# Group-normalised residual bottleneck with pixel-distance gate and three convolutions

A Trainium2 kernel in raw Bass, and a series of changes to it. Each change is traced through the code, then its result is given.

Samples are handled in pairs held in a four-slot `x_ring`, and each engine runs its own instruction stream, ordered only by explicit semaphores. For each sample the kernel normalises by groups, forms a Gram matrix over the 196 pixels in `gram_ps` and `corner_ps`, turns it into damped distances in `d0` and `d1`, and derives a gate whose product with the normalised sample is added back into the ring. A second normalisation feeds three convolutions, each taken as three float32r products of high and low parts, with squares on scalar and affine steps on vector. The prologues prepare the first pairs, and `step` then overlaps the convolutions of pair t with the preparation of pairs t+1 to t+3. On scalar, vector, gpsimd and sync the body runs through `steps`, while tensor peels `step(0)` itself.

## The inputs

The reference program's inputs, by name, type and shape:

~~~text
x: float32 [128, 1024, 14, 14]
L1_conv_w1: float32 [256, 1024, 1, 1]
L1_conv_w2: float32 [256, 256, 3, 3]
L1_conv_w3: float32 [1024, 256, 1, 1]
L1_conv_g1: float32 [256]
L1_conv_b1: float32 [256]
L1_conv_m1: float32 [256]
L1_conv_v1: float32 [256]
L1_conv_g2: float32 [256]
L1_conv_b2: float32 [256]
L1_conv_m2: float32 [256]
L1_conv_v2: float32 [256]
L1_conv_g3: float32 [1024]
L1_conv_b3: float32 [1024]
L1_conv_m3: float32 [1024]
L1_conv_v3: float32 [1024]
~~~

## The kernel

This version passes the check below. Parts that the changes do not touch are left out, as marked.

~~~python
from contextlib import ExitStack
import concourse.bass as bass
from concourse import mybir
F32 = mybir.dt.float32
F32R = mybir.dt.float32r
ALU = mybir.AluOpType
ACT = mybir.ActivationFunctionType
P = 128
SIDE = 14
S = SIDE * SIDE
C = 1024
CJ = C // P
MID = 256
MC = MID // P
ROW = CJ * S
S1 = S - P
PAD = SIDE + 2
TAPS = 9
SLOTS = 4
ZB = 4
BANKS = 4
GROUP_PARTS = 4
GN_EPS = 1e-5
BN_EPS = 1e-5
W1, W2, W3 = CJ * MID, MC * TAPS * MID, MC * C
W_EARLY = W1 + C
W_ALL = W1 + W2 + W3
W_MID = W_EARLY + 2 * ROW
BN_COLS = MC + MC + CJ
BN_LAST = 2 * MC
STAT_PIECES = 4
HALVES = (slice(0, CJ // 2), slice(CJ // 2, CJ))
CONSTS = S + S1 + P
def build(nc, x, weights, bn, identity, consts, out):
# ... lines 35 to 37 left out
    with ExitStack() as ctx:
        def sb(name, shape, dt=F32):
            return ctx.enter_context(nc.sbuf_tensor(name, shape, dt))
        def sem(name):
            return ctx.enter_context(nc.semaphore(name))
# ... lines 43 to 86 left out
        conv_ps = [ctx.enter_context(nc.psum_tensor(f"conv_ps{b}", [P, 512], F32)) for b in range(BANKS)]
        gram_ps = [ctx.enter_context(nc.psum_tensor(f"gram_ps{s}", [P, 512], F32)) for s in range(2)]
        corner_ps = ctx.enter_context(nc.psum_tensor("corner_ps", [P, 512], F32))
        stat_ps = ctx.enter_context(nc.psum_tensor("stat_ps", [P, 512], F32))
# ... lines 91 to 110 left out
        PRODUCTS = ((0, 0), (0, 1), (1, 0))
# ... lines 112 to 163 left out
        def valid(j):
            return not isinstance(j, int) or 0 <= j < pairs
        def after(eng, s, value):
            if not isinstance(value, int) or value > 0:
                eng.wait_ge(s, value)
        def steps(eng, step):
            def one(q, k):
                step(SLOTS * q + k, lambda o: (k + o) % SLOTS, lambda o: q + (k + o) // SLOTS)
            whole = pairs // SLOTS - 1
            if whole > 0:
                with eng.Fori(0, whole) as q:
                    for k in range(SLOTS):
                        one(q, k)
            for k in range(SLOTS):
                one(whole, k)
        block = ctx.enter_context(nc.Block())
        @block.sync
        def _(sp):
            def load(pair, slot, half):
                sp.dma_start(x_ring[:, slot, :, HALVES[half]].rearrange("p s j n -> p s (j n)"),
                             pair[:, :, HALVES[half].start * S:HALVES[half].stop * S]).then_inc(x_loaded[slot], 16)
# ... lines 185 to 188 left out
            sp.dma_start(eye_raw, identity).then_inc(eye_loaded, 16)
            sp.dma_start(w_raw[0], weights[:, w_cols[0]]).then_inc(weights_loaded[0], 16)
            for half in range(2):
                load(x_pairs[1], 1, half)
            for i in (1, 2):
                sp.dma_start(w_raw[i], weights[:, w_cols[i]]).then_inc(weights_loaded[i], 16)
            sp.wait_ge(w_lo_done[1], 1)
            for half in range(2):
                load(x_pairs[2], 2, half)
            sp.wait_ge(eye_done, 1)
            sp.wait_ge(w_lo_done[2], 1)
            def step(t, slot, visit):
                if valid(t + 3):
                    for half in range(2):
                        after(sp, stored[half][slot(3)], 16 * visit(3))
                        load(x_pairs[bass.ds(t + 3, 1)].rearrange("q p s n -> (q p) s n"), slot(3), half)
                for half in range(2):
                    for i in range(ZB):
                        sp.wait_ge(added[i], 2 * t + 1 + half)
                    sp.dma_start(out_pairs[bass.ds(t, 1)].rearrange("q p s n -> (q p) s n")[
                                     :, :, HALVES[half].start * S:HALVES[half].stop * S],
                                 x_ring[:, slot(0), :, HALVES[half]].rearrange("p s j n -> p s (j n)")
                                 ).then_inc(stored[half][slot(0)], 16)
            steps(sp, step)
            for half in range(2):
                for i in range(SLOTS):
                    sp.wait_ge(stored[half][i], 16 * (pairs // SLOTS))
        @block.gpsimd
        def _(pool):
            nc.gpsimd.memset(ones[:, :], 1.0)
            nc.gpsimd.memset(h1_hi[:, :, :, :, :].bitcast(F32), 0.0)
            nc.gpsimd.memset(h1_lo[:, :, :, :, :].bitcast(F32), 0.0).then_inc(fills_done, 1)
            def w_lo_of(i):
                pool.wait_ge(w_hi_done, i + 1)
                nc.gpsimd.tensor_tensor(w_lo[:, w_cols[i]], w_raw[i], w_hi[:, w_cols[i]].bitcast(F32), ALU.subtract
                                        ).then_inc(w_lo_done[i], 1)
            w_lo_of(0)
            pool.wait_ge(bn_chain, 9)
            def x1_and_u(b, slot):
                for s in range(2):
                    n = 2 * b + s
                    at = x_ring[:, slot, s]
                    if not (isinstance(b, int) and n == 1):
                        pool.wait_ge(f1_again, n + 1)
                        pool.wait_ge(m_done, n + 1)
                        nc.gpsimd.tensor_tensor(scratch[:, s], scratch[:, s],
                                                m_all[:, s].unsqueeze(1).to_broadcast([P, CJ, S]),
                                                ALU.mult).then_inc(m_f1, 1)
                    pool.wait_ge(m_f1, n + 1)
                    nc.gpsimd.tensor_tensor(at, scratch[:, s], at, ALU.add).then_inc(x1_done, 1)
                if isinstance(b, int) and b == 0:
                    w_lo_of(1)
                pool.wait_ge(affine_done[1], b + 1)
                after(pool, u_done, 2 * b)
                nc.gpsimd.tensor_tensor(u_scale, affine2[:, 0, :, 0], ones[:, 0:1].to_broadcast([P, 2]), ALU.add)
                nc.gpsimd.tensor_tensor(u_shift, affine2[:, 0, :, 1:2].to_broadcast([P, 2, CJ]),
                                        bn_shift[:, BN_LAST:].unsqueeze(1).to_broadcast([P, 2, CJ]), ALU.add
                                        ).then_inc(u_terms, 1)
                for s in range(2):
                    n = 2 * b + s
                    at = x_ring[:, slot, s]
                    pool.wait_ge(u_terms, b + 1)
                    pool.wait_ge(f2_full, n + 1)
                    pool.wait_ge(pieces_done[1], n + 1)
                    nc.gpsimd.tensor_tensor(u_gate[:, s:s + 1], u_scale[:, s:s + 1], ones[:, :], ALU.mult)
                    for c in range(CJ):
                        last = nc.gpsimd.tensor_scalar(at[:, c], at[:, c], u_scale[:, s:s + 1], u_shift[:, s, c:c + 1],
                                                       ALU.mult, ALU.add)
                    last.then_inc(u_done, 1)
            def step(t, slot, visit):
                if valid(t + 1):
                    x1_and_u(t + 1, slot(1))
            x1_and_u(0, 0)
            steps(pool, step)
        @block.scalar
        def _(act):
# ... lines 265 to 267 left out
            def w_hi_of(i):
                act.wait_ge(weights_loaded[i], 16)
                nc.scalar.activation(w_hi[:, w_cols[i]], w_raw[i], ACT.Copy).then_inc(w_hi_done, 1)
            def root_var(n, j):
                act.wait_ge(var_done[n], j + 1)
                nc.scalar.activation(std[n][:, :], var[n][:, :], ACT.Sqrt).then_inc(std_done[n], 1)
            def f1_of(j, s, slot):
                act.wait_ge(affine_done[0], j + 1)
                after(act, f2_lo, 2 * j + s - 3)
                nc.scalar.activation(f_full[:, s], x_ring[:, slot, s], ACT.Identity,
                                     bias=affine1[:, slot, s, 1:2], scale=affine1[:, slot, s, 0:1]
                                     ).then_inc(f1_full, 1)
            def f1_again_of(j, s, slot):
                if isinstance(j, int) and j == 0:
                    act.wait_ge(w_lo_done[0], 1)
                after(act, x1_done, 2 * j + s - 1)
                nc.scalar.activation(scratch[:, s], x_ring[:, slot, s], ACT.Identity,
                                     bias=affine1[:, slot, s, 1:2], scale=affine1[:, slot, s, 0:1]
                                     ).then_inc(f1_again, 1)
            def f1_hi_of(j, s):
                act.wait_ge(f1_full, 2 * j + s + 1)
                after(act, gram_done, 2 * j + s)
                nc.scalar.activation(fa[:, :, 0], f_full[:, s], ACT.Copy).then_inc(f1_hi, 1)
            def f2_of(j, s, slot):
                act.wait_ge(affine_done[1], j + 1)
                if valid(j + 1):
                    act.wait_ge(f1_lo, 2 * j + s + 3)
                nc.scalar.activation(f_full[:, s], x_ring[:, slot, s], ACT.Identity,
                                     bias=affine2[:, 0, s, 1:2], scale=affine2[:, 0, s, 0:1]
                                     ).then_inc(f2_full, 1)
            def f2_hi_of(j, s):
                act.wait_ge(f2_full, 2 * j + s + 1)
                after(act, filled[1], 3 * j - 2)
                nc.scalar.activation(fb_hi[:, s], f_full[:, s], ACT.Copy).then_inc(f2_hi, 1)
            def copy_hl(j, s):
                act.wait_ge(diag_chain, 2 * (2 * j + s) + 1)
                nc.scalar.activation(hl0[:, :], gram_ps[s][:, S:2 * S], ACT.Copy)
                nc.scalar.activation(hl1[:, :], corner_ps[0:S1, S1:S1 + S], ACT.Copy).then_inc(hl_copied, 1)
            def root_d(j, s):
                act.wait_ge(clamped, 2 * j + s + 1)
                nc.scalar.activation(d0[:, s], d0[:, s], ACT.Sqrt, bias=sq0[:, s:s + 1], scale=-1.0)
                nc.scalar.activation(d1[:, s], d1[:, s], ACT.Sqrt, bias=sq1[:, s:s + 1], scale=-1.0
                                     ).then_inc(rooted, 1)
            def m_of(j, s):
                act.wait_ge(m_spread, 2 * j + s + 1)
                after(act, m_f1, 2 * j + s - 1)
                nc.scalar.activation(m_all[:, s], gram_ps[s][:, 0:S], ACT.Copy).then_inc(m_done, 1)
            def square(t, layer, m):
                bank = 2 * layer + m
                if layer == 0:
                    act.wait_ge(added[m], 2 * t)
                act.wait_ge(filled[bank], 3 * t + 1)
                if layer == 0:
                    to = z[:, m].rearrange("p (n s) -> p s n", s=2)
                    y = conv_ps[bank][:, 0:2 * S].rearrange("p (s n) -> p s n", s=2)
                else:
                    to, y = z[:, m], conv_ps[bank][:, 0:2 * S]
                nc.scalar.activation(to, y, ACT.Square, bias=1.0).then_inc(squared[bank], 1)
            def h_hi_of(t, layer, m):
                act.wait_ge(h_affine[layer], 2 * t + m + 1)
                if layer == 0:
                    nc.scalar.activation(h1_hi[:, m, 1:1 + SIDE, 1:1 + SIDE, :],
                                         z[:, m].rearrange("p (h w s) -> p h w s", s=2, h=SIDE), ACT.Copy
                                         ).then_inc(h_hi[0], 1)
                else:
                    nc.scalar.activation(h2_hi[:, m], z[:, m], ACT.Copy).then_inc(h_hi[1], 1)
            def square_last(t, j):
                bank, buf = j % BANKS, (j + MC) % ZB
                act.wait_ge(filled[bank], 3 * t + 2 + j // BANKS)
                act.wait_ge(added[buf], 2 * t + j // ZB)
                nc.scalar.activation(z[:, buf].rearrange("p (s n) -> p s n", s=2),
                                     conv_ps[bank][:, 0:2 * S].rearrange("p (n s) -> p s n", s=2),
                                     ACT.Square, bias=1.0).then_inc(squared[bank], 1)
            def step(t, slot, visit):
                a, b, c, e = valid(t + 2), valid(t + 1), valid(t), valid(t + 3)
                if a:
                    f1_of(t + 2, 0, slot(2))
                    f1_hi_of(t + 2, 0)
                if c:
                    square(t, 0, 0)
                if b:
                    m_of(t + 1, 1)
                if c:
                    h_hi_of(t, 0, 0)
                if a:
                    f1_of(t + 2, 1, slot(2))
                if c:
                    square(t, 0, 1)
                    h_hi_of(t, 0, 1)
                if a:
                    f1_hi_of(t + 2, 1)
                    copy_hl(t + 2, 0)
                    f1_again_of(t + 2, 0, slot(2))
                    f1_again_of(t + 2, 1, slot(2))
                    root_d(t + 2, 0)
                if b:
                    root_var(1, t + 1)
                if c:
                    square(t, 1, 0)
                    h_hi_of(t, 1, 0)
                if b:
                    f2_of(t + 1, 0, slot(1))
                    f2_hi_of(t + 1, 0)
                    f2_of(t + 1, 1, slot(1))
                    f2_hi_of(t + 1, 1)
                if c:
                    square(t, 1, 1)
                    h_hi_of(t, 1, 1)
                if a:
                    m_of(t + 2, 0)
                    copy_hl(t + 2, 1)
                if c:
                    for j in range(0, 4):
                        square_last(t, j)
                if a:
                    root_d(t + 2, 1)
                if c:
                    for j in range(4, 7):
                        square_last(t, j)
                if e:
                    root_var(0, t + 3)
                if c:
                    square_last(t, 7)
            root_var(0, 0)
            f1_of(0, 0, 0)
            f1_hi_of(0, 0)
            f1_of(0, 1, 0)
            w_hi_of(0)
            f1_hi_of(0, 1)
            copy_hl(0, 0)
            root_d(0, 0)
            f1_again_of(0, 0, 0)
            f1_again_of(0, 1, 0)
            root_var(0, 1)
            w_hi_of(1)
            m_of(0, 0)
            copy_hl(0, 1)
            f1_of(1, 0, 1)
            root_d(0, 1)
            f1_hi_of(1, 0)
            f1_of(1, 1, 1)
            m_of(0, 1)
            w_hi_of(2)
            f1_hi_of(1, 1)
            copy_hl(1, 0)
            root_var(1, 0)
            f2_of(0, 0, 0)
            f2_hi_of(0, 0)
            root_d(1, 0)
            f2_of(0, 1, 0)
            f2_hi_of(0, 1)
            copy_hl(1, 1)
            f1_again_of(1, 0, 1)
            f1_again_of(1, 1, 1)
            m_of(1, 0)
            root_var(0, 2)
            root_d(1, 1)
            steps(act, step)
        @block.vector
        def _(dve):
            dve.wait_ge(bn_loaded, 16)
            nc.vector.tensor_scalar_add(bn_in[:, 3, :], bn_in[:, 3, :], BN_EPS).then_inc(bn_chain, 1)
            dve.wait_ge(eye_loaded, 16)
            nc.vector.tensor_copy(eye, eye_raw)
            nc.vector.tensor_scalar(eye_once_twice[:, 1], eye_raw, 2.0, None, ALU.mult).then_inc(eye_done, 1)
            dve.wait_ge(const_loaded, 16)
            def batchnorm():
                dve.wait_ge(bn_std_done, 1)
                nc.vector.reciprocal(bn_std[:, :], bn_std[:, :]).then_inc(bn_chain, 1)
                dve.wait_ge(bn_chain, 2)
                nc.vector.tensor_tensor(bn_scale[:, :], bn_in[:, 3, :], bn_std[:, :], ALU.mult).then_inc(bn_chain, 1)
                dve.wait_ge(bn_chain, 3)
                nc.vector.tensor_tensor(bn_scale[:, :], bn_scale[:, :], bn_std[:, :], ALU.mult).then_inc(bn_chain, 1)
# ... lines 441 to 449 left out
                dve.wait_ge(bn_chain, 8)
                nc.vector.tensor_tensor(bn_shift[:, :], bn_in[:, 1, :], bn_shift[:, :], ALU.subtract).then_inc(bn_chain, 1)
            def stat_pieces(n, j, s, slot):
                row = x_ring[:, slot, s].rearrange("p (a j) n -> p a (j n)", a=STAT_PIECES)
                for a in range(STAT_PIECES):
                    last = nc.vector.bn_stats(pieces[n][:, s, a, :], row[:, a])
                last.then_inc(pieces_done[n], 1)
            def moments_of(n, j):
                dve.wait_ge(pieces_done[n], 2 * j + 2)
                nc.vector.tensor_copy(mean_sq[n][:, 0:1], pieces[n][:, 1, 0, 0:1])
                for s in range(2):
                    last = nc.vector.bn_aggr(moments[n][:, s, :], pieces[n][:, s].rearrange("p a e -> p (a e)"))
                last.then_inc(moments_chain[n], 1)
                dve.wait_ge(moments_chain[n], 2 * j + 1)
                nc.vector.tensor_tensor(mean_sq[n][:, :], moments[n][:, :, 0], moments[n][:, :, 0], ALU.mult
                                        ).then_inc(moments_chain[n], 1)
                dve.wait_ge(moments_chain[n], 2 * j + 2)
                nc.vector.tensor_tensor(moments[n][:, :, 1], moments[n][:, :, 1], mean_sq[n][:, :], ALU.add
                                        ).then_inc(moments_done[n], 1)
            def group_var(n, j):
                dve.wait_ge(group_summed[n], j + 1)
                nc.vector.tensor_copy(group[n][:, :, :].rearrange("p s e -> p (s e)"), stat_ps[:, 4 * n:4 * n + 4]
                                      ).then_inc(var_chain[n], 1)
                dve.wait_ge(var_chain[n], 3 * j + 1)
                nc.vector.tensor_tensor(mean_sq[n][:, :], group[n][:, :, 0], group[n][:, :, 0], ALU.mult
                                        ).then_inc(var_chain[n], 1)
                dve.wait_ge(var_chain[n], 3 * j + 2)
                nc.vector.tensor_tensor(var[n][:, :], group[n][:, :, 1], mean_sq[n][:, :], ALU.subtract
                                        ).then_inc(var_chain[n], 1)
                dve.wait_ge(var_chain[n], 3 * j + 3)
                nc.vector.tensor_scalar(var[n][:, :], var[n][:, :], 0.0, GN_EPS, ALU.max, ALU.add
                                        ).then_inc(var_done[n], 1)
            def affine_of(n, j, to):
                dve.wait_ge(std_done[n], j + 1)
                nc.vector.reciprocal(rec[n][:, :], std[n][:, :]).then_inc(scale_chain[n], 1)
                dve.wait_ge(scale_chain[n], 5 * j + 1)
                nc.vector.tensor_tensor(mean_sq[n][:, :], var[n][:, :], rec[n][:, :], ALU.mult
                                        ).then_inc(scale_chain[n], 1)
                dve.wait_ge(scale_chain[n], 5 * j + 2)
                nc.vector.tensor_tensor(mean_sq[n][:, :], mean_sq[n][:, :], rec[n][:, :], ALU.mult
                                        ).then_inc(scale_chain[n], 1)
                dve.wait_ge(scale_chain[n], 5 * j + 3)
                nc.vector.tensor_scalar(mean_sq[n][:, :], mean_sq[n][:, :], -0.5, 1.5, ALU.mult, ALU.add
                                        ).then_inc(scale_chain[n], 1)
                dve.wait_ge(scale_chain[n], 5 * j + 4)
                nc.vector.tensor_tensor(to[:, :, 0], mean_sq[n][:, :], rec[n][:, :], ALU.mult
                                        ).then_inc(scale_chain[n], 1)
                dve.wait_ge(scale_chain[n], 5 * j + 5)
                nc.vector.scalar_tensor_tensor(to[:, :, 1], group[n][:, :, 0], -1.0, to[:, :, 0],
                                               ALU.mult, ALU.mult).then_inc(affine_done[n], 1)
            def w_lo_last():
                dve.wait_ge(w_hi_done, 3)
                nc.vector.tensor_tensor(w_lo[:, w_cols[2]], w_raw[2], w_hi[:, w_cols[2]].bitcast(F32), ALU.subtract
                                        ).then_inc(w_lo_done[2], 1)
            def f1_lo_of(j, s):
                dve.wait_ge(f1_hi, 2 * j + s + 1)
                nc.vector.tensor_tensor(fa[:, :, 1], f_full[:, s], fa[:, :, 0].bitcast(F32), ALU.subtract
                                        ).then_inc(f1_lo, 1)
            def f2_lo_of(j, s):
                dve.wait_ge(f2_hi, 2 * j + s + 1)
                nc.vector.tensor_tensor(fb_lo[:, s], f_full[:, s], fb_hi[:, s].bitcast(F32), ALU.subtract
                                        ).then_inc(f2_lo, 1)
            def diag_of(j, s):
                n = 2 * j + s
                dve.wait_ge(gram_done, n + 1)
                nc.vector.tensor_tensor_reduce(
                    out=d0[:, :, 0:P], in0=gram_ps[s][:, 0:2 * S].rearrange("p (a n) -> p a n", a=2)[:, :, 0:P],
                    in1=eye_once_twice[:, :, :].bitcast(F32),
                    scale=1.0, scalar=0.0, op0=ALU.mult, op1=ALU.add, accum_out=sq0[:, s:s + 1])
                nc.vector.tensor_tensor_reduce(
                    out=d1[:, :, :], in0=corner_ps[0:S1, 0:2 * S].rearrange("p (a n) -> p a n", a=2)[:, :, 0:S1],
                    in1=eye_once_twice[0:S1, :, 0:S1].bitcast(F32),
                    scale=1.0, scalar=0.0, op0=ALU.mult, op1=ALU.add, accum_out=sq1[:, s:s + 1]
                    ).then_inc(diag_chain, 1)
                dve.wait_ge(diag_chain, 2 * n + 1)
                nc.vector.tensor_scalar(pixel0[:, s, 0:1], sq0[:, s:s + 1], -0.5, None, ALU.mult)
                nc.vector.tensor_scalar(pixel1[:, s, 0:1], sq1[:, s:s + 1], -0.5, None, ALU.mult
                                        ).then_inc(diag_chain, 1)
                dve.wait_ge(diag_chain, 2 * n + 2)
                nc.vector.scalar_tensor_tensor(pixel0[:, s, 1:2], sq0[:, s:s + 1], -0.5,
                                               pixel0[:, s, 0:1].bitcast(F32), ALU.mult, ALU.subtract)
                nc.vector.scalar_tensor_tensor(pixel1[:, s, 1:2], sq1[:, s:s + 1], -0.5,
                                               pixel1[:, s, 0:1].bitcast(F32), ALU.mult, ALU.subtract
                                               ).then_inc(diag_done, 1)
            def clamp(j, s):
                n = 2 * j + s
                dve.wait_ge(hl_copied, n + 1)
                dve.wait_ge(rows_added, n + 1)
                nc.vector.tensor_tensor(d0[:, s], gram_ps[s][:, 0:S], hl0[:, :].bitcast(F32), ALU.add)
                nc.vector.tensor_tensor(d1[:, s], corner_ps[0:S1, 0:S1], hl1[:, P:S].bitcast(F32), ALU.add
                                        ).then_inc(clamp_chain, 1)
                dve.wait_ge(clamp_chain, n + 1)
                nc.vector.tensor_scalar(d0[:, s], d0[:, s], 2.0, sq0[:, s:s + 1], ALU.mult, ALU.min)
                nc.vector.tensor_scalar(d1[:, s], d1[:, s], 2.0, sq1[:, s:s + 1], ALU.mult, ALU.min
                                        ).then_inc(clamped, 1)
            def damp(j, s):
                dve.wait_ge(rooted, 2 * j + s + 1)
                nc.vector.tensor_tensor_reduce(out=d0[:, s], in0=d0[:, s], in1=dist0, scale=1.0, scalar=0.0,
                                               op0=ALU.mult, op1=ALU.add, accum_out=sum0[:, s:s + 1])
                nc.vector.tensor_tensor(d1[:, s], d1[:, s], dist1, ALU.mult).then_inc(damped, 1)
            def new_m(j, s):
                n = 2 * j + s
                dve.wait_ge(sums_done, n + 1)
                nc.vector.tensor_copy(sum1[:, s:s + 1], gram_ps[s][0:S1, S:S + 1])
                nc.vector.reciprocal(rec0[:, s:s + 1], sum0[:, s:s + 1]).then_inc(m_chain, 1)
                dve.wait_ge(m_chain, 3 * n + 1)
                nc.vector.reciprocal(rec1[:, s:s + 1], sum1[:, s:s + 1]).then_inc(m_chain, 1)
                dve.wait_ge(m_chain, 3 * n + 2)
                for to in (m0[:, s:s + 1], pixel0[:, s, 0:1]):
                    nc.vector.tensor_scalar(to, sum0[:, s:s + 1], 1.0 / S, rec0[:, s:s + 1], ALU.mult, ALU.mult)
                for to in (m1[:, s:s + 1], pixel1[:, s, 0:1]):
                    last = nc.vector.tensor_scalar(to, sum1[:, s:s + 1], 1.0 / S, rec1[:, s:s + 1],
                                                   ALU.mult, ALU.mult)
                last.then_inc(m_chain, 1)
                dve.wait_ge(m_chain, 3 * n + 3)
                nc.vector.tensor_tensor(pixel0[:, s, 1:2], m0[:, s:s + 1], pixel0[:, s, 0:1].bitcast(F32),
                                        ALU.subtract)
                nc.vector.tensor_tensor(pixel1[:, s, 1:2], m1[:, s:s + 1], pixel1[:, s, 0:1].bitcast(F32),
                                        ALU.subtract).then_inc(m_split, 1)
            def h_affine_of(t, layer, m):
                col = MC * layer + m
                dve.wait_ge(squared[2 * layer + m], 3 * t + 1)
                nc.vector.tensor_scalar(z[:, m], z[:, m], bn_scale[:, col:col + 1], bn_shift[:, col:col + 1],
                                        ALU.mult, ALU.add).then_inc(h_affine[layer], 1)
            def h_lo_of(t, layer, m):
                dve.wait_ge(h_hi[layer], 2 * t + m + 1)
                if layer == 0:
                    inner = (slice(None), m, slice(1, 1 + SIDE), slice(1, 1 + SIDE), slice(None))
                    nc.vector.tensor_tensor(h1_lo[inner], z[:, m].rearrange("p (h w s) -> p h w s", s=2, h=SIDE),
                                            h1_hi[inner].bitcast(F32), ALU.subtract).then_inc(h_lo[0], 1)
                else:
                    nc.vector.tensor_tensor(h2_lo[:, m], z[:, m], h2_hi[:, m].bitcast(F32), ALU.subtract
                                            ).then_inc(h_lo[1], 1)
            def add_last(t, j, slot):
                if j == 0:
                    dve.wait_ge(u_done, 2 * t + 2)
                dve.wait_ge(squared[j % BANKS], 3 * t + 2 + j // BANKS)
                at, buf = x_ring[:, slot, :, j], (j + MC) % ZB
                nc.vector.scalar_tensor_tensor(at, z[:, buf].rearrange("p (s n) -> p s n", s=2),
                                               bn_scale[:, BN_LAST + j:BN_LAST + j + 1], at,
                                               ALU.mult, ALU.add).then_inc(added[buf], 1)
            def step(t, slot, visit):
# ... lines 592 to 662 left out
                if e:
                    affine_of(0, t + 3, affine1[:, slot(3)])
            dve.wait_ge(x_loaded[0], 32)
            for s in range(2):
                stat_pieces(0, 0, s, 0)
            moments_of(0, 0)
            group_var(0, 0)
            affine_of(0, 0, affine1[:, 0])
            batchnorm()
            f1_lo_of(0, 0)
# ... lines 673 to 675 left out
            moments_of(0, 1)
            diag_of(0, 0)
            clamp(0, 0)
            f1_lo_of(0, 1)
            damp(0, 0)
            new_m(0, 0)
            group_var(0, 1)
            affine_of(0, 1, affine1[:, 1])
            diag_of(0, 1)
            clamp(0, 1)
            damp(0, 1)
            new_m(0, 1)
            dve.wait_ge(m_f1, 1)
            dve.wait_ge(f1_again, 2)
            dve.wait_ge(m_done, 2)
            nc.vector.tensor_tensor(scratch[:, 1], scratch[:, 1], m_all[:, 1].unsqueeze(1).to_broadcast([P, CJ, S]),
                                    ALU.mult).then_inc(m_f1, 1)
            f1_lo_of(1, 0)
            dve.wait_ge(x1_done, 1)
            stat_pieces(1, 0, 0, 0)
            dve.wait_ge(x1_done, 2)
            stat_pieces(1, 0, 1, 0)
            moments_of(1, 0)
            diag_of(1, 0)
            group_var(1, 0)
            affine_of(1, 0, affine2[:, 0])
            f1_lo_of(1, 1)
            clamp(1, 0)
            f2_lo_of(0, 0)
            damp(1, 0)
            f2_lo_of(0, 1)
            dve.wait_ge(sums_done, 3)
            diag_of(1, 1)
            w_lo_last()
            new_m(1, 0)
            dve.wait_ge(x_loaded[2], 32)
            for s in range(2):
                stat_pieces(0, 2, s, 2)
            moments_of(0, 2)
            group_var(0, 2)
            clamp(1, 1)
            affine_of(0, 2, affine1[:, 2])
            damp(1, 1)
            steps(dve, step)
        @block.tensor
        def _(pe):
            pe.wait_ge(fills_done, 1)
            pe.wait_ge(const_loaded, 16)
            pe.wait_ge(eye_done, 1)
            def gram(j, s):
                n = 2 * j + s
                after(pe, m_done, n - 1)
                pe.wait_ge(f1_lo, n + 1)
                for c in range(CJ):
                    nc.tensor.matmul(gram_ps[s][:, 0:2 * S], fa[:, c, 0, 0:P],
                                     fa[:, c].rearrange("p a n -> p (a n)"),
                                     start=c == 0, stop=False, skip_group_check=True)
                after(pe, clamped, n)
                for c in range(CJ):
                    last = nc.tensor.matmul(corner_ps[0:S1, 0:S1 + S], fa[:, c, 0, P:S],
                                            fa[:, c].rearrange("p a n -> p (a n)")[:, P:2 * S],
                                            start=c == 0, stop=False, skip_group_check=True)
                last.then_inc(gram_done, 1)
            def add_lh(s):
                nc.tensor.matmul(gram_ps[s][:, 0:P], hl0[:, 0:P], eye, start=False, stop=False,
                                 skip_group_check=True)
                nc.tensor.matmul(gram_ps[s][:, P:S], hl1[:, 0:P], eye[0:S1, 0:S1], start=False, stop=False,
                                 skip_group_check=True)
                nc.tensor.matmul(corner_ps[0:S1, 0:S1], hl1[:, P:S], eye[0:S1, 0:S1], start=False, stop=False,
                                 skip_group_check=True)
            def spread_pixels(s, other_rows, start):
                for i in range(2):
                    of0 = pixel0[:, s, i:i + 1].to_broadcast([P, P])
                    of1 = pixel1[:, s, i:i + 1].to_broadcast([S1, P])
                    nc.tensor.matmul(gram_ps[s][:, 0:P], of0, eye, start=start and i == 0, stop=False,
                                     skip_group_check=True)
                    last = nc.tensor.matmul(gram_ps[s][:, P:S], of1, eye[0:S1, 0:S1], start=False, stop=i == 1,
                                            skip_group_check=True)
                    if other_rows:
                        last = nc.tensor.matmul(corner_ps[0:S1, 0:S1], pixel1[:, s, i:i + 1].to_broadcast([S1, S1]),
                                                eye[0:S1, 0:S1], start=False, stop=i == 1, skip_group_check=True)
                return last
            def add_rows(j, s):
                pe.wait_ge(diag_done, 2 * j + s + 1)
                pe.wait_ge(hl_copied, 2 * j + s + 1)
                add_lh(s)
                spread_pixels(s, other_rows=True, start=False).then_inc(rows_added, 1)
            def sum_rows(j, s):
                pe.wait_ge(damped, 2 * j + s + 1)
                nc.tensor.matmul(gram_ps[s][0:S1, S:S + 1], d0[:, s, P:S], ones[:, :], start=True, stop=False)
                nc.tensor.matmul(gram_ps[s][0:S1, S:S + 1], d1[:, s], ones[0:S1, :], start=False, stop=True
                                 ).then_inc(sums_done, 1)
            def spread_m(j, s):
                pe.wait_ge(m_split, 2 * j + s + 1)
                spread_pixels(s, other_rows=False, start=True).then_inc(m_spread, 1)
            def sum_group(n, j):
                pe.wait_ge(moments_done[n], j + 1)
                if n == 1 and valid(j + 1):
                    after(pe, var_chain[0], 3 * j + 4)
                if n == 0:
                    after(pe, var_chain[1], 3 * j - 5)
                nc.tensor.matmul(stat_ps[:, 4 * n:4 * n + 4], group_mean,
                                 moments[n][:, :, :].rearrange("p s e -> p (s e)"),
                                 start=True, stop=True).then_inc(group_summed[n], 1)
            def conv1(t, m):
                if isinstance(t, int) and t == 0 and m == 0:
                    pe.wait_ge(w_lo_done[0], 1)
                if m == 0:
                    pe.wait_ge(f2_lo, 2 * t + 2)
                pe.wait_ge(squared[m], 3 * t)
                for j in range(CJ):
                    for i, (w, f) in enumerate(PRODUCTS):
                        last = nc.tensor.matmul(conv_ps[m][:, 0:2 * S], w1[w][:, j, m * P:(m + 1) * P],
                                                fb[f][:, :, j], start=(j == 0 and i == 0),
                                                stop=(j == CJ - 1 and i == 2))
                last.then_inc(filled[m], 1)
            def conv2(t, m, k, taps=(1, 0, 2)):
                bank = 2 + m
                if isinstance(t, int) and t == 0 and m == 0 and k == 0:
                    pe.wait_ge(w_lo_done[1], 1)
                    pe.wait_ge(w_lo_done[2], 1)
                if k == 0:
                    pe.wait_ge(squared[bank], 3 * t)
                if m == 0 and 1 in taps:
                    pe.wait_ge(h_lo[0], 2 * t + k + 1)
                for dy in taps:
                    top, bottom = max(1 - dy, 0), SIDE - max(dy - 1, 0)
                    for dx in (1, 0, 2):
# ... lines 804 to 806 left out
                        for i, (w, f) in enumerate(PRODUCTS):
                            last = nc.tensor.matmul(to, w2[w][:, k, 3 * dy + dx, m * P:(m + 1) * P],
                                                    h1[f][:, k, top + dy:bottom + dy, left + dx:right + dx, :]
                                                    .rearrange("p h w s -> p h (w s)"),
                                                    start=(k == 0 and dy == 1 and dx == 1 and i == 0),
                                                    stop=(k == MC - 1 and dy == 2 and dx == 2 and i == 2))
                if k == MC - 1 and 2 in taps:
                    last.then_inc(filled[bank], 1)
            def conv3(t, j, inputs=range(MC)):
                bank = j % BANKS
                if 0 in inputs:
                    pe.wait_ge(squared[bank], 3 * t + 1 + j // BANKS)
                for k in inputs:
                    if j == 0:
                        pe.wait_ge(h_lo[1], 2 * t + k + 1)
                    for i, (w, f) in enumerate(PRODUCTS):
                        last = nc.tensor.matmul(conv_ps[bank][:, 0:2 * S], w3[w][k][:, j], h2[f][:, k],
                                                start=(k == 0 and i == 0), stop=(k == MC - 1 and i == 2))
                if MC - 1 in inputs:
                    last.then_inc(filled[bank], 1)
            def step(t):
                a, b, c, e = valid(t + 2), valid(t + 1), valid(t), valid(t + 3)
                if c:
                    conv1(t, 0)
                if isinstance(t, int) and t == 0:
                    conv1(0, 1)
                    spread_m(1, 0)
                    sum_group(0, 2)
                    add_rows(1, 1)
                    sum_rows(1, 1)
                    spread_m(1, 1)
                else:
                    if b:
                        spread_m(t + 1, 1)
                    if c:
                        conv1(t, 1)
                if a:
                    gram(t + 2, 0)
                if c:
                    conv2(t, 0, 0)
                if a:
                    add_rows(t + 2, 0)
                if c:
                    conv2(t, 0, 1, taps=[1])
                if b:
                    sum_group(1, t + 1)
                if c:
                    conv2(t, 0, 1, taps=[0, 2])
                    conv2(t, 1, 0)
                if a:
                    sum_rows(t + 2, 0)
                if c:
                    conv2(t, 1, 1)
                if a:
                    spread_m(t + 2, 0)
                    gram(t + 2, 1)
                if c:
                    for k in range(MC):
                        for j in range(0, 2):
                            conv3(t, j, inputs=[k])
                if a:
                    add_rows(t + 2, 1)
                if c:
                    for j in range(2, 6):
                        conv3(t, j)
                if e:
                    sum_group(0, t + 3)
                if c:
                    for j in range(6, 8):
                        conv3(t, j)
                if a:
                    sum_rows(t + 2, 1)
            sum_group(0, 0)
            gram(0, 0)
            sum_group(0, 1)
            add_rows(0, 0)
            sum_rows(0, 0)
            gram(0, 1)
            spread_m(0, 0)
            add_rows(0, 1)
            sum_rows(0, 1)
            spread_m(0, 1)
            gram(1, 0)
            sum_group(1, 0)
            add_rows(1, 0)
            gram(1, 1)
            sum_rows(1, 0)
            step(0)
            if pairs > 4:
                with pe.Fori(1, pairs - 3) as t:
                    step(t)
            for t in range(max(pairs - 3, 0), pairs):
                step(t)
def constants():
    import numpy as np
    at = np.stack(np.meshgrid(np.arange(SIDE), np.arange(SIDE), indexing="ij")).reshape(2, -1)
    d2 = ((at[:, :, None] - at[:, None, :]) ** 2).sum(0).astype(np.float32)
    dist = np.exp(-d2 / np.float32(2.0 * (0.15 * SIDE) ** 2)).astype(np.float32)
    table = np.zeros((P, CONSTS), np.float32)
    table[:, 0:S] = dist[0:P]
    table[0:S1, S:S + S1] = dist[P:, P:]
    p = np.arange(P) // GROUP_PARTS
    table[:, S + S1:] = (p[:, None] == p[None, :]) / np.float32(GROUP_PARTS)
    return table
# ... lines 911 to 927 left out
def kernel(**inputs):
    import concourse.bacc as bacc
    from concourse.bass_utils import run_bass_kernel_spmd
    nc = bacc.Bacc("TRN2", target_bir_lowering=False, num_devices=1)
    arrays = laid_out(inputs)
    args = [nc.dram_tensor(n, v.shape, F32, kind="ExternalInput").ap() for n, v in arrays.items()]
    out = nc.dram_tensor("out", arrays["x"].shape, F32, kind="ExternalOutput").ap()
    build(nc, *args, out)
    r = run_bass_kernel_spmd(nc, [arrays], core_ids=[0])
    return r.results[0]["out"]
~~~

## The check

Each version is built for the chip and then run in the instruction-level simulator with its race detector on. The run must end, and the outputs must be finite and agree with the reference within bounds. A version can fail by a data race (a PSUM bank conflict among them), a semaphore race, a deadlock, NaN or inf, wrong values, a read of memory that it has not written, or a refusal by the build. The simulator fills memory that was never written with NaN and refuses most reads of bytes that still belong to an earlier tile.

## Change 1, to the kernel above

~~~diff
--- before.py
+++ after.py
@@ -341,7 +341,8 @@
             def step(t, slot, visit):
                 a, b, c, e = valid(t + 2), valid(t + 1), valid(t), valid(t + 3)
                 if a:
-                    f1_of(t + 2, 0, slot(2))
+                    if not (isinstance(t, int) and t == 0):
+                        f1_of(t + 2, 0, slot(2))
                     f1_hi_of(t + 2, 0)
                 if c:
                     square(t, 0, 0)
@@ -416,11 +417,12 @@
             root_d(1, 0)
             f2_of(0, 1, 0)
             f2_hi_of(0, 1)
-            copy_hl(1, 1)
             f1_again_of(1, 0, 1)
             f1_again_of(1, 1, 1)
+            root_var(0, 2)
+            f1_of(2, 0, 2)
+            copy_hl(1, 1)
             m_of(1, 0)
-            root_var(0, 2)
             root_d(1, 1)
             steps(act, step)
         @block.vector
@@ -704,17 +706,16 @@
             f2_lo_of(0, 0)
             damp(1, 0)
             f2_lo_of(0, 1)
-            dve.wait_ge(sums_done, 3)
-            diag_of(1, 1)
             w_lo_last()
-            new_m(1, 0)
             dve.wait_ge(x_loaded[2], 32)
             for s in range(2):
                 stat_pieces(0, 2, s, 2)
             moments_of(0, 2)
             group_var(0, 2)
+            new_m(1, 0)
+            affine_of(0, 2, affine1[:, 2])
+            diag_of(1, 1)
             clamp(1, 1)
-            affine_of(0, 2, affine1[:, 2])
             damp(1, 1)
             steps(dve, step)
         @block.tensor
@@ -727,8 +728,7 @@
                 after(pe, m_done, n - 1)
                 pe.wait_ge(f1_lo, n + 1)
                 for c in range(CJ):
-                    nc.tensor.matmul(gram_ps[s][:, 0:2 * S], fa[:, c, 0, 0:P],
-                                     fa[:, c].rearrange("p a n -> p (a n)"),
+                    nc.tensor.matmul(gram_ps[s][:, 0:2 * S], fa[:, c, 0, 0:P], fa[:, c].rearrange("p a n -> p (a n)"),
                                      start=c == 0, stop=False, skip_group_check=True)
                 after(pe, clamped, n)
                 for c in range(CJ):
@@ -774,8 +774,7 @@
                     after(pe, var_chain[0], 3 * j + 4)
                 if n == 0:
                     after(pe, var_chain[1], 3 * j - 5)
-                nc.tensor.matmul(stat_ps[:, 4 * n:4 * n + 4], group_mean,
-                                 moments[n][:, :, :].rearrange("p s e -> p (s e)"),
+                nc.tensor.matmul(stat_ps[:, 4 * n:4 * n + 4], group_mean, moments[n][:, :, :].rearrange("p s e -> p (s e)"),
                                  start=True, stop=True).then_inc(group_summed[n], 1)
             def conv1(t, m):
                 if isinstance(t, int) and t == 0 and m == 0:
@@ -829,9 +828,10 @@
                 if c:
                     conv1(t, 0)
                 if isinstance(t, int) and t == 0:
+                    sum_rows(1, 0)
+                    sum_group(0, 2)
                     conv1(0, 1)
                     spread_m(1, 0)
-                    sum_group(0, 2)
                     add_rows(1, 1)
                     sum_rows(1, 1)
                     spread_m(1, 1)
@@ -890,7 +890,6 @@
             sum_group(1, 0)
             add_rows(1, 0)
             gram(1, 1)
-            sum_rows(1, 0)
             step(0)
             if pairs > 4:
                 with pe.Fori(1, pairs - 3) as t:
~~~

The change issues `root_var(0, 2)` and `f1_of(2, 0, 2)` in the scalar prologue, guards `f1_of` in the scalar `step`, and reorders prologue work on vector and tensor around `new_m(1, 0)` and `sum_rows(1, 0)`. Two things are to be checked: whether `f1_of` runs exactly once per sample, keeping `f1_full` matched to its waits, and whether `sum_rows(1, 0)` finishes reading `d0` and `d1` before `diag_of(1, 1)` writes them.

The scalar body is traced by `steps`. With this kernel's 64 pairs `whole` is 15, and the body stands inside `Fori(0, whole)` with `t` equal to `SLOTS * q + k`, a loop expression. There `isinstance(t, int)` is false, so the guard still emits `f1_of(t + 2, 0, slot(2))`. At q = 0, k = 0 it writes `f_full[:, 0]` for pair 2 a second time.

The prologue's five `f1_of` calls have already brought `f1_full` to 5. `f1_hi_of(2, 0)` waits for 2 * 2 + 0 + 1 = 5, so it reads `f_full` without waiting for the sixth increment, which is the repeated write's. Queue order does not make a same-engine read-after-write safe, so this is a data race. The repeat stores equal values, but the count stays one ahead, leaving every later `f1_hi_of` one increment short on new values.

`new_m(1, 0)` waits for `sums_done` at 3, given by the last matmul of `sum_rows(1, 0)`, and stands before `diag_of(1, 1)`. That place holds.

Verdict: it fails with a data race.

Result: the version failed with a data race.

~~~text
RaceCondition: Single-core race (core 0)
READ(f_full) without proper synchronization with prior op WRITE(f_full) which is Activation instruction #45, but this READ is only synchronized with Activation instructions through #41.
Prior Instruction I-742 : ACT Activation wait:S[f2_lo]>=R[Activation_tmp_739] out=[dt.float32@f_full_set:[[3136, 128], [1, 1568]]] in=[dt.float32@x_ring_set+6272:[[12544, 128], [1, 1568]], dt.float32@affine1_set+9:[[16, 128], [1, 1]], dt.float32@affine1_set+8:[[16, 128], [1, 1]], 0] func=ActivationFunctionType.Identity  update:S[f1_full]++1
Current Instruction I-747 : ACT Activation wait:S[gram_done]>=R[Activation_tmp_737] out=[dt.float32r@fa_set:[[3136, 128], [392, 8], [1, 196]]] in=[dt.float32@f_full_set:[[3136, 128], [1, 1568]], 0, 1, 0] func=ActivationFunctionType.Copy  update:S[f1_hi]++1
~~~

## Change 2, to the kernel above

~~~diff
--- before.py
+++ after.py
@@ -704,10 +704,8 @@
             f2_lo_of(0, 0)
             damp(1, 0)
             f2_lo_of(0, 1)
-            dve.wait_ge(sums_done, 3)
             diag_of(1, 1)
             w_lo_last()
-            new_m(1, 0)
             dve.wait_ge(x_loaded[2], 32)
             for s in range(2):
                 stat_pieces(0, 2, s, 2)
~~~

The change removes the wait for `sums_done` at 3 and the call `new_m(1, 0)` from the vector prologue, leaving the other calls in order. Two things are to be checked: whether `sum_rows(1, 0)` finishes reading `d0` and `d1` before `diag_of(1, 1)` writes them, and whether `m_chain` and `m_split` still reach every value that later `new_m` and `spread_m` calls wait for.

On tensor, `sum_rows(1, 0)` follows `gram(1, 1)`. `diag_of(1, 1)` now opens on `gram_done` at 4, which `gram(1, 1)` gives before `sum_rows(1, 0)` is issued. The latest vector work behind that count is `after(pe, clamped, n)` with n = 3, which is `clamp(1, 0)`. `damp(1, 0)` comes later on vector and writes all of `d0[:, 0]`. `diag_of` uses `d0[:, :, 0:P]`, both samples, as scratch, so its first instruction overwrites columns 0 to 127 of `d0[:, 0]` with no wait covering the write by `damp`. This is a data race on `d0`. Its second instruction also overwrites `d1[:, 0]`, which `sum_rows(1, 0)` may still be reading on tensor. That conflict comes one instruction later.

Each `new_m` adds three to `m_chain` and one to `m_split`. The prologue now ends at 6 and 2. `spread_m(1, 0)` waits for `m_split` at 3, and a call with n = 3 would raise `m_chain` to 7 and wait for 10. This second fault would be a deadlock, but vector meets `diag_of(1, 1)` first.

Verdict: it fails with a data race.

Result: the version failed with a data race.

~~~text
RaceCondition: Single-core race (core 0)
WRITE(d0) without proper synchronization with prior op WRITE(d0) which is DVE instruction #147, but this WRITE is only synchronized with DVE instructions through #145.
Prior Instruction I-1775 : DVE TENSOR_TENSOR_REDUCE wait:S[rooted]>=3 out=[dt.float32@d0_set:[[392, 128], [1, 196]], dt.float32@sum0_set:[[2, 128], [1, 1]]] in=[dt.float32@d0_set:[[392, 128], [1, 196]], dt.float32@const_set:[[392, 128], [1, 196]], 0, 1] isa_opcode=174 verify=True op_name=TENSOR_TENSOR_REDUCE rd1_en=True subdim=0 shape=CustomDveShape.TTSS imm2=0.0 row=1 perf_max=0 stateful=False 
[cut]
~~~

## Change 3, to the kernel above

~~~diff
--- before.py
+++ after.py
@@ -715,6 +715,7 @@
             group_var(0, 2)
             clamp(1, 1)
             affine_of(0, 2, affine1[:, 2])
+            new_m(1, 0)
             damp(1, 1)
             steps(dve, step)
         @block.tensor
@@ -727,8 +728,7 @@
                 after(pe, m_done, n - 1)
                 pe.wait_ge(f1_lo, n + 1)
                 for c in range(CJ):
-                    nc.tensor.matmul(gram_ps[s][:, 0:2 * S], fa[:, c, 0, 0:P],
-                                     fa[:, c].rearrange("p a n -> p (a n)"),
+                    nc.tensor.matmul(gram_ps[s][:, 0:2 * S], fa[:, c, 0, 0:P], fa[:, c].rearrange("p a n -> p (a n)"),
                                      start=c == 0, stop=False, skip_group_check=True)
                 after(pe, clamped, n)
                 for c in range(CJ):
@@ -774,8 +774,7 @@
                     after(pe, var_chain[0], 3 * j + 4)
                 if n == 0:
                     after(pe, var_chain[1], 3 * j - 5)
-                nc.tensor.matmul(stat_ps[:, 4 * n:4 * n + 4], group_mean,
-                                 moments[n][:, :, :].rearrange("p s e -> p (s e)"),
+                nc.tensor.matmul(stat_ps[:, 4 * n:4 * n + 4], group_mean, moments[n][:, :, :].rearrange("p s e -> p (s e)"),
                                  start=True, stop=True).then_inc(group_summed[n], 1)
             def conv1(t, m):
                 if isinstance(t, int) and t == 0 and m == 0:
@@ -829,10 +828,10 @@
                 if c:
                     conv1(t, 0)
                 if isinstance(t, int) and t == 0:
+                    sum_group(0, 2)
+                    add_rows(1, 1)
                     conv1(0, 1)
                     spread_m(1, 0)
-                    sum_group(0, 2)
-                    add_rows(1, 1)
                     sum_rows(1, 1)
                     spread_m(1, 1)
                 else:
~~~

The change adds a call `new_m(1, 0)` before `damp(1, 1)` in the vector prologue and moves `sum_group(0, 2)` and `add_rows(1, 1)` ahead of `conv1(0, 1)` on tensor. Two things are to be checked: whether `m_chain` and `m_split` counts match the per-sample thresholds in `new_m` and `spread_m`, and whether `pixel0` and `pixel1` stay unchanged while `spread_m(1, 0)` reads them.

The vector prologue already calls `new_m(1, 0)` after `w_lo_last()`, so the added line repeats it with n = 2. Each call adds three to `m_chain` and one to `m_split`, so the repeat begins at 9 and 3. It finds `sums_done` at 3, writes `sum1[:, s:s + 1]` by `tensor_copy`, and then `dve.wait_ge(m_chain, 3 * n + 1)` asks for only 7. The reciprocal into `rec1` therefore reads `sum1` with no wait covering that copy, which is a data race. `spread_pixels` writes only columns 0 to S - 1 of `gram_ps[0]`, so the copy restores the value already held, and a chip would not be harmed at this read.

The repeat follows `affine_of(0, 2)`, which waits for `root_var(0, 2)`. Scalar issues that after `m_of(1, 0)` has awaited `m_spread` at 3, so `spread_m(1, 0)` has finished reading `pixel0` and `pixel1`. A second fault lies in `m_split`: the repeat would raise it to 4, the value `spread_m(1, 1)` awaits, with sample 3 not yet computed. That increment ends the call, after the `sum1` read.

Verdict: it fails with a data race.

Result: the version failed with a data race.

~~~text
RaceCondition: Single-core race (core 0)
READ(sum1) without proper synchronization with prior op WRITE(sum1) which is DVE instruction #196, but this READ is only synchronized with DVE instructions through #194.
Prior Instruction I-1849 : DVE TensorCopy wait:S[sums_done]>=3 out=[dt.float32@sum1_set:[[2, 68], [1, 1]]] in=[dt.float32@gram_ps0_set+196:[[512, 68], [1, 1]]] 
Current Instruction I-1852 : DVE Reciprocal wait:S[m_chain]>=7 out=[dt.float32@rec1_set:[[2, 68], [1, 1]]] in=[dt.float32@sum1_set:[[2, 68], [1, 1]]]  update:S[m_chain]++1
~~~
